# A change to a kernel

A Trainium2 kernel in raw Bass. Each change is traced through the code before it is run; then its result is given, and at the end why.

## The inputs

From the reference program:

~~~python
kernel_name = 'mk_gnn_resnorm_d4_gnn_r8_ad32a9'
~~~

The reference program's inputs, by name, type and shape:

~~~text
x: float32 [6250, 256]
src: int32 [100000]
dst: int32 [100000]
edge_type_8: int32 [100000]
L0_gnn_weight: float32 [8, 256, 256]
L0_gnn_h_bias: float32 [256]
L0_gnn_loop_weight: float32 [256, 256]
L1_gnn_W_l: float32 [256, 256]
L1_gnn_b_l: float32 [256]
L1_gnn_W_r: float32 [256, 256]
L1_gnn_gamma: float32 [256]
L1_gnn_beta: float32 [256]
L2_gnn_W0: float32 [256, 256]
L2_gnn_al0: float32 [4, 64]
L2_gnn_ar0: float32 [4, 64]
L2_gnn_W1: float32 [256, 256]
L2_gnn_al1: float32 [4, 64]
L2_gnn_ar1: float32 [4, 64]
L2_gnn_W2: float32 [256, 256]
L2_gnn_al2: float32 [4, 64]
L2_gnn_ar2: float32 [4, 64]
L3_gnn_W: float32 [256, 256]
~~~

## The kernel

This version passes the check below. Parts that the changes do not touch are left out, as marked.

~~~python
import concourse.bass as bass
from concourse import mybir
from contextlib import ExitStack
FP = mybir.dt.float32
BF = mybir.dt.bfloat16
I32 = mybir.dt.int32
ALU = mybir.AluOpType
ACT = mybir.ActivationFunctionType
AX = mybir.AxisListType
P = 128
N = 6250
E = 100000
D = 256
# ... lines 14 to 16 left out
NB = -(-N // P)
NBA = NB + 1
NP = NB * P
LAST = N - (NB - 1) * P
T = -(-E // P)
TAIL = E - (T - 1) * P
CH = -(-T // P)
RING = 32
UG = 16
GV = 3
GRING = GV * UG
S = -(-(T + NB - 1) // RING) * RING
KG = S // UG
assert KG % GV == 1
SC = -(-(S + UG) // P)
SP_ = SC * P
RT = SC * P
# ... lines 34 to 37 left out
LN_EPS = 1e-5
BN_EPS = 1e-5
L2_EPS = 1e-12
HALF = 0.5 ** 0.5
# ... lines 42 to 58 stand in the diff
    whole = sum(UG - (len(BY_POOL) if q in SHARED else 0) for q in range(k))
    return whole + sum(1 for i in range(j + 1) if k not in SHARED or i not in BY_POOL)
def block_at(s):
    return next(i for i in range(NB) if s <= (i + 1) * E // (NB * P) + i or i == NB - 1)
def tile_by(s):
    return min(s - block_at(s), T - 1)
def done_by(i):
    return -(-(i + 1) * (T + NB - 1) // NB)
class Chain:
    def __init__(self, eng, sem, at=0):
        self.eng, self.sem, self.at, self.n = eng, sem, at, 0
# ... lines 70 to 74 left out
    def link(self, ins):
        self.done(ins)
        self.met()
# ... lines 78 to 80 left out
def build(nc, x, src, dst, etype, w_rel, h_bias, w_loop, w_l, b_l, w_r, gamma, beta,
# ... lines 82 to 84 left out
    def sb(name, shape, dt, c=None):
        return (c or ctx).enter_context(nc.sbuf_tensor(name, shape, dt))
    def sem(name):
        if name not in sems:
            sems[name] = nc.alloc_semaphore(name=name)
        return sems[name]
    tiles_gathered = nc.alloc_semaphore(name="tiles_gathered")
    waits_met = nc.alloc_semaphore(name="waits_met")
    def clear_sems():
        numbers = sorted(s.num for s in sems.values())
        with nc.Block() as block:
            @block.gpsimd
            def _(pool):
                while numbers:
                    lo = hi = numbers.pop(0)
                    while numbers and numbers[0] == hi + 1:
                        hi = numbers.pop(0)
# ... lines 102 to 108 left out
    block_of = sb("block_of", [1, S], I32)
    places = sb("places", [1, NBA, 2], I32)
    valid = sb("valid", [P, NBA], FP)
    first_tiles = sb("first_tiles", [P, TRING // 2], I32)
# ... lines 113 to 122 left out
    tables = [nc.dram_tensor(f"table{i}", (NB * P, W4 if i in (2, 3, 4) else D), FP, kind="Internal").ap()
              for i in range(1, 6)]
    near_dram = nc.dram_tensor("near_dram", (RT + 2, 2, FW), FP, kind="Internal").ap()
    index_dram = nc.dram_tensor("index_dram", (P, SP_), I32, kind="Internal").ap()
    src_dram = nc.dram_tensor("src_dram", (P, SP_), I32, kind="Internal").ap()
    mneg_dram = nc.dram_tensor("mneg_dram", (P, SP_), FP, kind="Internal").ap()
    first_index_dram = nc.dram_tensor("first_index_dram", (P, SP_), I32, kind="Internal").ap()
    slot_dram = nc.dram_tensor("slot_dram", (1, S), I32, kind="Internal").ap()
# ... lines 131 to 134 left out
    def steps_and_first_table():
# ... lines 136 to 139 left out
        f = sb("fields", [P, SC, 2, P], FP, c)
        rows_src, rows_tile = (sb(f"{q}_s", [P, SP_], I32, c) for q in ("rows_src", "rows_tile"))
        mneg = sb("mneg_s", [P, SP_], FP, c)
        g = sb("near", [P, SC, 2, FW], FP, c)
        g_step = sb("near_step", [P, SC, 2, FW - P // 2], FP, c)
        bits = sb("bits", [P, 7, SC], FP, c)
        dst_i, src_i, typ_i = (sb(f"{q}_i", [P, SC, P], I32, c) for q in ("dst", "src", "typ"))
        first, num, zero, shift, ids, key, rank, cnt, diag, below = (sb(q, [P, NB], FP, c) for q in (
            "first", "num", "zero", "shift", "ids", "key", "rank", "cnt", "diag", "below"))
# ... lines 149 to 151 left out
        thr_of = sb("thr_of", [P, 1], FP, c)
        inside = sb("inside", [P, 1], FP, c)
        edge_tile = sb("edge_tile", [P, 1], I32, c)
        step, blk, til, blk128, id_of, tile, slot_f, lane, cont_f = (sb(q, [P, SC], FP, c) for q in (
# ... lines 156 to 161 stand in the diff
        ind0 = sb("ind0", [P, SC, NB], FP, c)
        f_flat = f[:].rearrange("p c q e -> p (c q e)")
        marks16 = f_flat.bitcast(BF)[:, 0:2 * SP_].rearrange("p (c q e) -> p c q e", q=2, e=P)
        as_fp = lambda a: a[:].bitcast(FP)
# ... lines 166 to 173 left out
        d16 = sb("d16", [P, SC, P], BF, c)
        as_rows = lambda a, n: a[:].rearrange("p a b -> p (a b)")[:, n * SC * P:(n + 1) * SC * P].rearrange("p (c e) -> p c e", e=P)
# ... lines 176 to 178 left out
        whole = sb("whole", [P, 2, SC], FP, c)
# ... lines 180 to 193 left out
        rest = T - 1 - full * P
        e0 = full * P * P
        assert SC == CH
# ... lines 197 to 200 left out
        with nc.Block() as block:
            @block.gpsimd
            def _(pool):
# ... lines 204 to 226 left out
                def read_windows(k, index):
                    nc.gpsimd.indirect_dma_start(
                        out=g[:, k, :, :].rearrange("p f e -> p (f e)"), out_offset=None,
                        in_=near_dram.rearrange("q f e -> q (f e)"),
                        in_offset=bass.IndirectOffsetOnAxis(ap=index, axis=0)).then_inc(gth, 16)
# ... lines 232 to 239 left out
            def _(sp):
# ... lines 241 to 287 left out
            def _(dve):
# ... lines 289 to 312 left out
                ch.link(nc.vector.tensor_tensor(first[:], first[:], ps[7][:, 0:NB], ALU.add))
                nc.vector.tensor_scalar(num[:, NB - 1:NB], first[:, NB - 1:NB], -1.0, float(E), ALU.mult, ALU.add)
                ch.link(nc.vector.tensor_tensor(num[:, 0:NB - 1], first[:, 1:NB], first[:, 0:NB - 1], ALU.subtract))
# ... lines 316 to 327 left out
                ch.link(nc.vector.tensor_tensor(less[:], at_rank[:], by_inner(first), ALU.mult))
                ch.link(nc.vector.tensor_reduce(first[:], less[:], op=ALU.add, axis=AX.X))
                ch.link(nc.vector.tensor_scalar(place_f[:, :, 0], ordered[0:1, :], float(P), None, ALU.mult))
                ch.link(nc.vector.tensor_scalar(place_f[:, :, 1], place_f[:, :, 0], float(LAST), float(N - P + LAST),
                                                ALU.add, ALU.min))
                nc.vector.tensor_copy(places[:], place_f[:])
                ch.link(nc.vector.tensor_scalar(valid[:], ordered[:], float(P), iota_p[:], ALU.mult, ALU.add))
                ch.link(nc.vector.tensor_scalar(valid[:], valid[:], float(N), None, ALU.is_lt))
                ch.link(nc.vector.tensor_tensor_scan(bounds[:, 1], num[:], zero[:], 0.0, ALU.add, ALU.add))
                ch.link(nc.vector.tensor_tensor(bounds[:, 0], bounds[:, 1], num[:], ALU.subtract))
                ch.link(nc.vector.scalar_tensor_tensor(out=shift[:], in0=ids[:], scalar=float(-P), in1=first[:], op0=ALU.mult,
                                                       op1=ALU.add))
                ch.link(nc.vector.tensor_tensor(shift[:], shift[:], bounds[:, 0], ALU.subtract))
# ... lines 341 to 345 left out
                nc.vector.tensor_tensor(ind[:], ends_at[:, 1].unsqueeze(1).to_broadcast([P, SC, NB]),
                                        step[:].unsqueeze(2).to_broadcast([P, SC, NB]), ALU.is_le)
                ch.link(nc.vector.tensor_tensor(ind0[:], ends_at[:, 0].unsqueeze(1).to_broadcast([P, SC, NB]),
                                                step[:].unsqueeze(2).to_broadcast([P, SC, NB]), ALU.is_le))
                nc.vector.tensor_reduce(blk[:], ind[:], op=ALU.add, axis=AX.X)
                ch.link(nc.vector.tensor_tensor(ind0[:], ind0[:], ind[:], ALU.subtract))
                ch.link(nc.vector.tensor_tensor(ind[:], ind0[:], shift[:].unsqueeze(1).to_broadcast([P, SC, NB]), ALU.mult))
                ch.link(nc.vector.tensor_reduce(til[:], ind[:], op=ALU.add, axis=AX.X))
                ch.link(nc.vector.scalar_tensor_tensor(out=til[:], in0=step[:], scalar=float(P), in1=til[:], op0=ALU.mult,
                                                       op1=ALU.add))
                ch.link(nc.vector.tensor_scalar(odd[:], til[:], 1.0 / P, float(P - 1) / P + (1.0 - P) / (2.0 * P), ALU.mult, ALU.add))
# ... lines 357 to 359 left out
                ch.link(nc.vector.scalar_tensor_tensor(out=odd[:], in0=odd[:], scalar=float(-P), in1=til[:], op0=ALU.mult,
                                                       op1=ALU.add))
                ch.link(nc.vector.tensor_scalar(odd[:], odd[:], float(P - 1), None, ALU.add))
                for b in range(7):
                    half = float(P >> (b + 1))
                    ch.link(nc.vector.tensor_scalar(bits[:, b], odd[:], half, None, ALU.is_ge))
                    ch.link(nc.vector.scalar_tensor_tensor(out=odd[:], in0=bits[:, b], scalar=-half, in1=odd[:], op0=ALU.mult,
                                                           op1=ALU.add))
                nc.vector.tensor_tensor(tile[:], step[:], blk[:], ALU.subtract)
                ch.link(nc.vector.tensor_scalar(lane[:], blk[:], -1.0, iota_p[:], ALU.mult, ALU.add))
                def quotient(to, a, n):
# ... lines 371 to 391 stand in the diff
                ch.link(nc.vector.tensor_scalar(blk128[:], id_of[:], float(P), None, ALU.mult))
                ch = Chain(dve, sem("rows_chain"))
                dve.wait_ge(gth, 16 * (SC + 1))
                n = FW
                for b in range(7):
                    half = P >> (b + 1)
                    n -= half
                    ch.link(nc.vector.tensor_tensor(g_step[:, :, :, 0:n], g[:, :, :, half:half + n], g[:, :, :, 0:n], ALU.subtract))
                    for k in range(SC):
# ... lines 401 to 409 left out
                ch.link(nc.vector.scalar_tensor_tensor(out=ms, in0=mr, scalar=float(-NP), in1=row_w, op0=ALU.mult, op1=ALU.add))
                ch.link(nc.vector.tensor_tensor(dd, dst_w, blk128[:].unsqueeze(2).to_broadcast([P, SC, P]), ALU.subtract))
                ch.link(nc.vector.tensor_scalar(ok, dd, 0.0, None, ALU.is_ge))
                ch.link(nc.vector.scalar_tensor_tensor(out=ok, in0=dd, scalar=float(P), in1=ok,
# ... lines 414 to 422 left out
                nc.vector.tensor_tensor(cont_f[:], ok[:, :, 0:1].rearrange("p c o -> p (c o)"),
                                        starts[:, :, 0:1].rearrange("p c o -> p (c o)"), ALU.subtract)
# ... lines 425 to 429 left out
                for k in range(SC):
                    col = slice(k * P, (k + 1) * P)
                    if k == SC - 1:
                        nc.vector.tensor_scalar(joins[:, 0], iota_f[:], lane[:, k:k + 1], None, ALU.is_equal).then_inc(marked, 1)
                    else:
                        nc.vector.tensor_scalar(joins[:, 0], iota_f[:], lane[:, k:k + 1], None, ALU.is_equal)
                        nc.vector.tensor_scalar(joins[:, 1], iota_f[:], float(-P), lane[:, k + 1:k + 2], ALU.add,
# ... lines 437 to 443 left out
                    if k == 0:
                        nc.vector.tensor_copy(first_tiles[:], ps[7][:, 0:TRING // 2])
# ... lines 446 to 450 left out
                dve.wait_ge(copied, SC)
                dve.wait_ge(rows_copied, SC)
                nc.vector.tensor_copy(cont[:], crow.rearrange("o (k u) -> o u k", u=UG)[:, 0])
                nc.vector.tensor_copy(slot_of[:], srow[:, 0:S])
                nc.vector.tensor_copy(block_of[:], brow[:, 0:S]).then_inc(packed, 1)
            @block.scalar
            def _(act):
# ... lines 458 to 473 left out
            def _(pe):
# ... lines 475 to 490 left out
                def turn_steps(k):
# ... lines 492 to 496 left out
                    for j, a in enumerate((dd[:, k, :], mrow[:, k, :], ms[:, k, :])):
                        nc.tensor.transpose(ps[6][:, j * P:(j + 1) * P], a, ident[:])
                    nc.tensor.transpose(ps[6][0:1, 3 * P:4 * P], cont_f[:, k:k + 1], ident[:])
                    for j, a in enumerate((ms, mr)):
                        to = ps[7][:, j * P:(j + 1) * P]
                        nc.tensor.matmul(to, a[:, k, :], joins[:, 0], start=True, stop=k == SC - 1)
                        if k < SC - 1:
# ... lines 504 to 506 left out
                def turn_rows(k):
                    pe.wait_ge(copied, k + 1)
                    nc.tensor.transpose(ps[6][0:1, 0:P], blk[:, k:k + 1], ident[:])
                    nc.tensor.transpose(ps[6][0:1, P:2 * P], slot_f[:, k:k + 1], ident[:]).then_inc(turned_rows, 1)
# ... lines 511 to 513 left out
                for i in range(NB):
# ... lines 515 to 518 left out
                    elif 0 <= i - TURNS_AT < 2 * SC:
# ... lines 520 to 533 left out
    why_place = "make_steps places blocks at their first rows, and their last rows inside the output"
    def place_of(eng, i, what, top):
        r = eng.value_load(places[0:1, i, what:what + 1] if isinstance(i, int) else
                           places[0:1, bass.ds(i, 1), what:what + 1].rearrange("a o w -> a (o w)"), min_val=0, max_val=top)
        return nc.s_assert_within(r, 0, top, skip_runtime_bounds_check_because=why_place)
    slot_full = [nc.alloc_semaphore(name=f"slot_full{j}") for j in range(max(GRING, TRING))]
    used = [0] * len(slot_full)
    def gather_rows(pool, rows, width, table, index, step_done, ring):
        pool.sem_inc(step_done, ring)
        for n in range(S):
            if n % UG == UG - 1 and n // UG in OWN_BATCHES:
                continue
            if n >= ring:
                pool.wait_ge(step_done, n + 1)
            nc.gpsimd.indirect_dma_start(
                out=rows[:, n % ring, 0:width], out_offset=None, in_=table,
                in_offset=bass.IndirectOffsetOnAxis(ap=index[:, n:n + 1], axis=0),
            ).then_inc(slot_full[n % ring], 16)
    U8 = 8
# ... lines 553 to 559 stand in the diff
            if u in starts:
                return starts[u], (m - u) * U8 + j
        return None, None
    def aggregate(name, table, index, slots, with_deg, after, clear, fetch=False):
# ... lines 564 to 570 stand in the diff
        own_from = index_dram if fetch else first_index_dram
        hot = sb(f"hot_{name}", [P, nbuf, u8, P], FP, c)
        hot_ready, step_done, added, counted = (sem(f"{q}_{name}") for q in ("hot", "step", "added", "counted"))
        ones_set = sem(f"ones_{name}")
        index_in, slots_in = (sem(f"{q}_{name}") for q in ("index_in", "slots_in"))
        base = list(used)
        for j in range(TRING):
            used[j] += sum(1 for t in BY_POOL_TILES if place_in_ring(t) % TRING == j)
        count = ps[7][:, 0:P]
        after.added, after.banks = added, banks
        with nc.Block() as block:
            @block.gpsimd
            def _(pool):
                if with_deg:
                    nc.gpsimd.memset(rows[:, :, D:D + 1], 1.0).then_inc(ones_set, 1)
                for t in BY_POOL_TILES:
                    n = place_in_ring(t)
                    if fetch and t == TRING // 2:
                        pool.wait_ge(index_in, 16)
                    if n >= TRING:
                        pool.wait_ge(step_done, min(BY_POOL_TILES[n - TRING] + NB, S))
                    at = (first_tiles if fetch and t < TRING // 2 else index)[:, t:t + 1]
                    nc.gpsimd.indirect_dma_start(
                        out=rows[:, n % TRING, 0:D], out_offset=None, in_=table,
                        in_offset=bass.IndirectOffsetOnAxis(ap=at, axis=0),
                    ).then_inc(slot_full[n % TRING], 16)
            @block.sync
            def _(sp):
                if fetch:
                    half = TRING // 2
                    sp.dma_start(slots[:], slot_dram).then_inc(slots_in, 16)
                    sp.dma_start(index[:, half:SP_], index_dram[:, half:SP_]).then_inc(index_in, 16)
                after.sp_first(sp)
                regs = [sp.alloc_register(f"own{j}_{name}") for j in range(8)]
                def own_tile(i):
                    return OWN_EVERY * (i + 1) - 1
                def ask_index(i):
                    t = own_tile(i)
                    sp.dma_start(own_index[:, i % 2], own_from[:, t:t + 1].rearrange("p o -> o p"),
                                 allow_slow_non_contiguous=True).then_inc(own_in[i % 2], 16)
                ask_index(0)
                ask_index(1)
                for i in range(OWN):
                    if i >= 2:
                        sp.wait_ge(step_done, min(own_tile(i - 2) + NB, S))
                    sp.wait_ge(own_in[i % 2], 16 * (i // 2 + 1))
                    for lane in range(0, P, 8):
                        sp.load(regs, own_index[0:1, i % 2, lane:lane + 8])
                        for j, r in enumerate(regs):
                            row = nc.s_assert_within(sp.snap(r), 0, last_row, skip_runtime_bounds_check_because=why_row)
                            sp.dma_start(rows[lane + j:lane + j + 1, TRING + i % 2, 0:D],
                                         table[bass.ds(row, 1), :]).then_inc(own_full[i % 2], 16)
                    if i + 2 < OWN:
                        ask_index(i + 2)
            @block.vector
            def _(dve):
# ... lines 627 to 632 left out
                after.dve_first(dve)
                regs = [dve.alloc_register(f"block{j}_{name}") for j in range(4)]
                def one_hots(m):
                    if m >= nbuf:
                        dve.wait_ge(step_done, (m - nbuf + 1) * u8)
# ... lines 638 to 641 left out
                def accs(q):
                    dve.load(regs, block_of[0:1, q * 4:q * 4 + 4])
                    views = [agg[:, bass.ds(nc.s_assert_within(dve.snap(r), 0, NB, skip_runtime_bounds_check_because=why), 1),
                                 0:width].rearrange("p o w -> p (o w)") for r in regs]
                    for a in views:
                        dve.lower_ap(a)
                    return views
                def accumulate(n, acc):
                    dve.wait_ge(step_done, n + 1)
                    dve.wait_ge(added, banks + n)
                    nc.vector.tensor_tensor(acc, acc, ps[n % banks][:, 0:width], ALU.add).then_inc(added, 1)
                one_hots(0)
                for m in range(UNITS):
                    if m + 1 < UNITS:
                        one_hots(m + 1)
                    for j in range(u8):
# ... lines 658 to 660 left out
                        if i is not None:
                            after.dve(dve, i, at)
                        accumulate(m * u8 + j, acc[j % 4])
                for at in range(2 * u8):
                    after.dve(dve, NB - 1, at)
# ... lines 666 to 673 stand in the diff
                if with_deg:
                    pe.wait_ge(ones_set, 1)
                after.pe_first(pe)
                if fetch:
                    pe.wait_ge(slots_in, 16)
# ... lines 679 to 685 stand in the diff
                    return views
                landed, ahead = 0, rows_of(0)
                for m in range(UNITS):
                    pe.wait_ge(hot_ready, m + 1)
                    for j in range(u8):
                        n = m * u8 + j
                        i, at = follower(m, j)
                        if i is not None:
                            after.pe(pe, i, at)
                        if n % 4 == 0:
# ... lines 696 to 702 stand in the diff
                                u, turn = place_in_ring(landed) % TRING, place_in_ring(landed) // TRING
                                pe.wait_ge(slot_full[u], 16 * (base[u] + turn + 1))
                            landed += 1
                        nc.tensor.matmul(ps[n % banks][:, 0:width], hot[:, m % nbuf, j, :], mine[n % 4],
                                         start=True, stop=True).then_inc(step_done, 1)
                        if n % 4 == 2 and n + 2 < S:
                            ahead = rows_of(n // 4 + 1)
                for at in range(2 * u8):
                    after.pe(pe, NB - 1, at)
        c.close()
    G = 5
    def load(name, pairs):
        s = sem(f"load_{name}")
        with nc.Block() as block:
            @block.sync
            def _(sp):
                for out_, in_ in pairs:
                    sp.dma_start(out_, in_).then_inc(s, 16)
                sp.wait_ge(s, 16 * len(pairs))
# ... lines 722 to 724 left out
    class AfterA0:
# ... lines 726 to 746 left out
        def load_x(self, act, i):
            u = i % 2
            act.dma_start(self.xi[0:LAST, u, :], x[bass.ds(place_of(act, i, 0, (NB - 1) * P), LAST), :]).then_inc(self.x_in[u], 16)
            act.dma_start(self.xi[LAST:P, u, :], x[bass.ds(place_of(act, i, 1, N - P + LAST), P - LAST), :]).then_inc(self.x_in[u], 16)
# ... lines 751 to 754 left out
        def act_first(self, act):
            for n, a in enumerate((w_loop, w_l, w_r)):
                act.dma_start(self.w[:, n], w_view(a)).then_inc(self.weights, 16)
            act.dma_start(self.bias[:], h_bias.partition_broadcast(P)).then_inc(self.weights, 16)
            act.dma_start(self.bl[:], b_l.partition_broadcast(P)).then_inc(self.weights, 16)
            self.load_x(act, 0)
            self.load_x(act, 1)
            self.act_x(act, 0)
# ... lines 763 to 775 stand in the diff
            if i >= 2:
                act.wait_ge(self.ob_out[u], 16 * (i // 2))
            nc.scalar.copy(self.ob[:, u], ps[5][:, 0:D]).then_inc(self.ob_full, 1)
            act.wait_ge(self.ob_full, i + 1)
# ... lines 780 to 785 stand in the diff
        def dve(self, dve, i, at):
            sums, here = agg[:, i, 0:D], cur[:, i, :]
            if at == 0:
                dve.wait_ge(self.loop_done, i + 1)
                dve.wait_ge(self.x_in[i % 2], 32 * (i // 2 + 1))
# ... lines 791 to 812 left out
            elif at == 7:
                dve.wait_ge(self.inverse, i + 1)
                nc.vector.tensor_scalar(here, here, self.mv[:, 0:1], self.rstd[:], ALU.subtract,
# ... lines 816 to 860 left out
    class AfterA1:
# ... lines 862 to 896 left out
        def logit_weights(self, dve, q):
# ... lines 898 to 900 left out
                dve.wait_ge(self.in_heads, 3)
            nc.vector.tensor_tensor(self.t[:], w_g0[:, :, 0:D], self.av[:, q:q + 1, :].to_broadcast([P, 2, D]),
                                    ALU.mult).then_inc(self.in_heads, 1)
            dve.wait_ge(self.in_heads, 3 * q + 1)
# ... lines 905 to 911 stand in the diff
            nc.scalar.activation(self.squares[:, i % 2], agg[:, i, 0:D], ACT.Square,
# ... lines 913 to 920 stand in the diff
            a = agg[:, i, 0:D]
            if at == 0 and i == 0:
                nc.vector.tensor_scalar(self.less[:], valid[:], -1.0, None, ALU.mult).then_inc(self.less_made, 1)
            elif at in (1, 2) and i == 2:
# ... lines 925 to 963 left out
    class Layer1End:
# ... lines 965 to 967 left out
        def dve(self, dve):
# ... lines 969 to 972 left out
            ch.link(nc.vector.tensor_tensor(var[:], var[:], self.sq[:], ALU.subtract))
# ... lines 974 to 979 left out
        def act(self, act):
            act.wait_ge(self.chain, 4)
            nc.scalar.activation(self.var[:], self.var[:], ACT.Sqrt, bias=eps[:]).then_inc(self.rooted, 1)
    def heads(a):
        return a.rearrange("p (h w) -> p h w", h=H)
    def first_gat_table(c, w):
# ... lines 986 to 1001 left out
        with nc.Block() as block:
            @block.gpsimd
            def _(pool):
                nc.gpsimd.memset(er_all[:, NB:NBA, :], 0.0).then_inc(cleared, 1)
            @block.vector
            def _(dve):
# ... lines 1008 to 1044 left out
            def _(act):
# ... lines 1046 to 1075 left out
            def _(pe):
# ... lines 1077 to 1094 left out
            def _(sp):
# ... lines 1096 to 1111 left out
    def next_attention(n):
        class BesideGat:
# ... lines 1114 to 1131 left out
            def weigh(self, dve, at):
                q, part = divmod(at, 2)
# ... lines 1134 to 1144 left out
            def dve(self, dve, k, at):
# ... lines 1146 to 1166 left out
                elif at == 7:
                    dve.wait_ge(self.weighed, i + 1)
                    if n == 0:
                        if i == 0:
                            dve.wait_ge(self.moved, 16)
                        nc.vector.tensor_tensor(cur[:, i, :], self.part[:], cur[:, i, :], ALU.add).then_inc(self.joined, 1)
# ... lines 1173 to 1175 left out
            def turn(self, pe, i):
# ... lines 1177 to 1211 left out
            def act(self, act, k, at):
                if at == 7 and BATCH_OF.get(k - 1) is not None:
                    self.copy_out(act, BATCH_OF[k - 1])
                elif at == UG and BATCH_OF.get(k) is not None:
                    self.copy_xt(act, BATCH_OF[k])
# ... lines 1217 to 1239 left out
    class BesideLast:
# ... lines 1241 to 1306 left out
        def roots(self, act, g):
            of = self.group(g)
            act.wait_ge(self.spread, of.stop)
            nc.scalar.activation(self.root[:, of], self.mv[:, of, 1:2].rearrange("p b o -> p (b o)"), ACT.Sqrt,
                                 bias=eps[:]).then_inc(self.rooted, 1)
        def turn(self, pe, j, bank):
# ... lines 1313 to 1344 left out
        def act(self, act, k, at):
            i, before = BATCH_OF.get(k), BATCH_OF.get(k - 1)
            if at == 3 and before is not None and before % LAG == LAG - 1:
                self.roots(act, before // LAG)
            elif at == 7 and before is not None and before >= LAG:
                self.copy_out(act, before - LAG, slot_bank)
            elif at == UG and i is not None and i >= LAG:
                self.copy_xt(act, i - LAG, slot_bank)
# ... lines 1353 to 1371 left out
        def pe_last(self, pe):
            pe.wait_ge(self.added, self.banks + S)
# ... lines 1374 to 1379 left out
        def act_last(self, act):
            first = self.rest[0]
# ... lines 1382 to 1395 left out
    def aggregate_gat(name, table, beside, of_kind):
        c = ExitStack()
        rows = sb(f"rows_{name}", [P, GRING, W4], FP, c)
# ... lines 1399 to 1416 left out
        own = sb(f"own_{name}", [P, 2, W4], FP, c)
# ... lines 1418 to 1424 left out
        (step_done, added, hot_ready, hott_ready, el_ready, elt_done, ends_ready, rows_in, ends_copied, carried, flat_ready,
         init_ready, init_read, fwd2_done, scans_done, topt_done, er_done, er_read, z_summed, z_leaky, z_less, z_ready,
         ex_ready, weights_in, am_ready, fac_done, fac_read, rescaled, scaled, counted, borders,
         rest) = (sem(f"{q}_{name}") for q in names)
# ... lines 1429 to 1436 left out
        after = of_kind(c, added, banks, moved)
        R4 = UG * H
        count, lane = ps[7][:, 0:P], ps[7][:, P:P + 1]
# ... lines 1440 to 1456 left out
        def ahead(eng, regs, q, view):
            eng.load(regs, block_of[0:1, q * 4:q * 4 + 4])
            views = [view(nc.s_assert_within(eng.snap(r), 0, NB, skip_runtime_bounds_check_because=why)) for r in regs]
# ... lines 1460 to 1462 left out
        with nc.Block() as block:
            @block.gpsimd
            def _(pool):
# ... lines 1466 to 1473 left out
            def _(sp):
# ... lines 1475 to 1489 left out
                regs = [sp.alloc_register(f"own{j}_{name}") for j in range(8)]
                def ask_index(i):
                    t = own_step(i)
                    sp.dma_start(own_index[:], src_dram[:, t:t + 1].rearrange("p o -> o p"),
                                 allow_slow_non_contiguous=True).then_inc(own_in, 16)
                def own_rows(i, lo, hi):
                    if lo == 0:
                        if i >= 2:
                            sp.wait_ge(step_done, GRING + own_step(i - 2) + 1)
                        sp.wait_ge(own_in, 16 * (i + 1))
                    for lane in range(lo, hi, 8):
                        sp.load(regs, own_index[0:1, lane:lane + 8])
                        for j, r in enumerate(regs):
                            row = nc.s_assert_within(sp.snap(r), 0, table.shape[0] - 1,
                                                     skip_runtime_bounds_check_because=why_row)
                            sp.dma_start(own[lane + j:lane + j + 1, i % 2, :],
                                         table[bass.ds(row, 1), :]).then_inc(own_full[i % 2], 16)
# ... lines 1507 to 1509 left out
                behind = GV + 2
# ... lines 1511 to 1519 left out
            def _(dve):
                nc.vector.memset(whole[:], -BIG).then_inc(borders, 1)
                part = lambda q: er3[:, :, :, q:q + 1].rearrange("p b h o -> p b (h o)")
                nc.vector.tensor_copy(part(0), er_all[:]).then_inc(er_parts, 1)
# ... lines 1524 to 1526 left out
                nc.vector.tensor_tensor(er_rest, er_all[:], part(0), ALU.subtract).then_inc(er_parts, 1)
                dve.wait_ge(er_parts, 2)
                nc.vector.tensor_copy(part(1), er_rest).then_inc(er_parts, 1)
                dve.wait_ge(er_parts, 3)
                nc.vector.tensor_tensor(er_rest, er_rest, part(1), ALU.subtract).then_inc(er_parts, 1)
                dve.wait_ge(er_parts, 4)
                nc.vector.tensor_copy(part(2), er_rest).then_inc(er_parts, 1)
# ... lines 1534 to 1539 left out
                def one_hots(k, part):
                    if k:
                        dve.wait_ge(step_done, GRING + (k - 1) * UG + half * (part + 1))
# ... lines 1543 to 1610 left out
                def logits(k):
# ... lines 1612 to 1619 left out
                    nc.vector.tensor_tensor(z[:, 0], z[:, 0], z[:, 1], ALU.subtract).then_inc(z_less, 1)
# ... lines 1621 to 1636 left out
                def accumulate(k, j, acc):
# ... lines 1638 to 1640 left out
                    dve.wait_ge(step_done, GRING + k * UG + j + 1)
# ... lines 1642 to 1645 left out
                regs = [dve.alloc_register(f"block{j}_{name}") for j in range(4)]
# ... lines 1647 to 1660 left out
                for k in range(KG):
# ... lines 1662 to 1697 left out
                    for j in range(13, 16):
                        accumulate(k, j, acc[j - 12])
                        if j == 14 and n:
                            first = accs(n, 0)
# ... lines 1702 to 1704 left out
            def _(act):
# ... lines 1706 to 1730 left out
            def _(pe):
                def turn(k):
# ... lines 1733 to 1766 left out
                def sums(k, lo, hi):
                    for j in range(lo, hi):
# ... lines 1769 to 1779 left out
                        nc.tensor.matmul(ps[j % banks][:, 0:W4], hot[:, j, :], step_rows(k, j),
                                         start=True, stop=True).then_inc(step_done, 1)
                regs = [pe.alloc_register(f"block{j}_{name}") for j in range(4)]
# ... lines 1783 to 1792 left out
                for k in range(KG):
                    n = k + 1 if k + 1 < KG else None
                    sums(k, 0, 1)
                    if n:
                        turn(n)
# ... lines 1798 to 1820 left out
                after.pe_last(pe)
# ... lines 1822 to 1833 left out
    def layer3():
        c = ExitStack()
        again = (sb("rows_tile_a5", [P, SP_], I32, c), sb("slot_of_a5", [1, S], I32, c))
        aggregate("a5", tables[4], *again, False, AfterA5(c), True, fetch=True)
        c.close()
    class AfterA5:
# ... lines 1840 to 1847 left out
                "joined", "stats", "spread", "rooted", "inverse", "normed", "tail_out"))
        def sp_first(self, sp):
            pass
        def dve_first(self, dve):
# ... lines 1852 to 1867 stand in the diff
        def dve(self, dve, i, at):
            here = cur[:, i, :]
            if at == 0:
                dve.wait_ge(self.added, self.banks + done_by(i))
# ... lines 1872 to 1882 left out
            elif at == 6:
# ... lines 1884 to 1886 left out
                nc.vector.tensor_scalar(self.ob[:, i % 2], here, self.mv[:, 0:1], self.rstd[:], ALU.subtract,
# ... lines 1888 to 1893 left out
    row0 = c_row0.enter_context(nc.sbuf_tensor("row0", [P, SP_], I32, side="right"))
    slot_of = c_row0.enter_context(nc.sbuf_tensor("slot_of", [1, S], I32, side="right"))
# ... lines 1896 to 1907 left out
    again = (sb("rows_tile_a1", [P, SP_], I32, c), sb("slot_of_a1", [1, S], I32, c))
# ... lines 1909 to 1913 left out
    rows_src = sb("rows_src", [P, SP_], I32)
# ... lines 1915 to 1943 left out
~~~

## The check

Each version is built for the chip and then run in the instruction-level simulator with its race detector on. The run must end, and the outputs must be finite and agree with the reference within bounds. A version can fail by a data race, a semaphore race, a deadlock, NaN or inf, wrong values, a read of memory that it has not written, or a refusal by the build. The simulator fills memory that was never written with NaN and refuses most reads of bytes that still belong to an earlier tile.

## Change 1, to the kernel above

~~~diff
--- before.py
+++ after.py
@@ -42,17 +42,24 @@
 ROUND = 1.5 * 2.0 ** 23
 COUNT_AT, EDGES_AT, TURNS_AT, ROWS_AFTER, WHOLE_AFTER = 4, 7, 22, 23, 38
 FW = 2 * P + 2
-TRING = 60
+TRING = 57
 OWN_EVERY = 60
 OWN = T // OWN_EVERY
-def is_own(t):
+ACT_EVERY, ACT_SHIFT = 112, 2
+BY_ACT = (T + ACT_SHIFT) // ACT_EVERY
+BLOCK_ROWS = 24
+def is_sp(t):
     return t % OWN_EVERY == OWN_EVERY - 1
+def is_act(t):
+    return (t + ACT_SHIFT) % ACT_EVERY == ACT_EVERY - 1
+def act_tile(i):
+    return ACT_EVERY * (i + 1) - 1 - ACT_SHIFT
 def place_in_ring(t):
-    return t - t // OWN_EVERY
+    return t - t // OWN_EVERY - (t + ACT_SHIFT) // ACT_EVERY
 OWN_BATCHES = tuple(range(4, KG - 2, 5))
 def own_step(i):
     return UG * OWN_BATCHES[i] + UG - 1
-BY_POOL_TILES = [t for t in range(T) if not is_own(t)]
+BY_POOL_TILES = [t for t in range(T) if not is_sp(t) and not is_act(t)]
 SHARED = (KG - 2, KG - 1)
 BY_POOL = (1, 3, 4, 6, 7, 9, 10, 12, 13, 15)
 def weighed_by_act(k, j):
@@ -156,6 +163,7 @@
             "step", "blk", "til", "blk128", "id_of", "tile", "slot_f", "lane", "cont_f"))
         odd = sb("odd", [P, SC], FP, c)
         turn_of, own_of, parity = (sb(q, [P, SC], FP, c) for q in ("turn_of", "own_of", "parity"))
+        turn_act, act_of, place_act = (sb(q, [P, SC], FP, c) for q in ("turn_act", "act_of", "place_act"))
         joins = sb("joins", [P, 2, P], FP, c)
         til_i = sb("til_i", [P, SC], I32, c)
         ind = sb("ind", [P, SC, NB], FP, c)
@@ -371,21 +379,29 @@
                     ch.link(nc.vector.tensor_scalar(to[:], a[:], 1.0 / n, (1.0 - n) / (2.0 * n), ALU.mult, ALU.add))
                     ch.link(nc.vector.tensor_scalar(to[:], to[:], ROUND, None, ALU.add))
                     ch.link(nc.vector.tensor_scalar(to[:], to[:], -ROUND, None, ALU.add))
+                def own_place(turn, own, place, every, first):
+                    ch.link(nc.vector.scalar_tensor_tensor(out=own[:], in0=turn[:], scalar=float(-every), in1=own[:],
+                                                           op0=ALU.mult, op1=ALU.add))
+                    ch.link(nc.vector.tensor_scalar(own[:], own[:], float(every - 1), None, ALU.is_ge))
+                    quotient(place, turn, 2)
+                    ch.link(nc.vector.scalar_tensor_tensor(out=place[:], in0=place[:], scalar=-2.0, in1=turn[:],
+                                                           op0=ALU.mult, op1=ALU.add))
+                    ch.link(nc.vector.tensor_scalar(place[:], place[:], float(first), None, ALU.add))
+                ch.link(nc.vector.tensor_scalar(act_of[:], tile[:], float(ACT_SHIFT), None, ALU.add))
+                ch.link(nc.vector.tensor_copy(own_of[:], tile[:]))
                 quotient(turn_of, tile, OWN_EVERY)
-                ch.link(nc.vector.scalar_tensor_tensor(out=own_of[:], in0=turn_of[:], scalar=float(-OWN_EVERY), in1=tile[:],
-                                                       op0=ALU.mult, op1=ALU.add))
-                ch.link(nc.vector.tensor_scalar(own_of[:], own_of[:], float(OWN_EVERY - 1), None, ALU.is_ge))
-                quotient(parity, turn_of, 2)
-                ch.link(nc.vector.scalar_tensor_tensor(out=parity[:], in0=parity[:], scalar=-2.0, in1=turn_of[:],
-                                                       op0=ALU.mult, op1=ALU.add))
+                quotient(turn_act, act_of, ACT_EVERY)
+                own_place(turn_of, own_of, parity, OWN_EVERY, TRING)
+                own_place(turn_act, act_of, place_act, ACT_EVERY, TRING + 2)
                 ch.link(nc.vector.tensor_tensor(tile[:], tile[:], turn_of[:], ALU.subtract))
+                ch.link(nc.vector.tensor_tensor(tile[:], tile[:], turn_act[:], ALU.subtract))
                 quotient(slot_f, tile, TRING)
                 ch.link(nc.vector.scalar_tensor_tensor(out=slot_f[:], in0=slot_f[:], scalar=float(-TRING), in1=tile[:],
                                                        op0=ALU.mult, op1=ALU.add))
-                ch.link(nc.vector.scalar_tensor_tensor(out=parity[:], in0=parity[:], scalar=float(TRING), in1=slot_f[:],
-                                                       op0=ALU.add, op1=ALU.subtract))
-                ch.link(nc.vector.tensor_tensor(parity[:], parity[:], own_of[:], ALU.mult))
-                ch.link(nc.vector.tensor_tensor(slot_f[:], slot_f[:], parity[:], ALU.add))
+                for own, place in ((own_of, parity), (act_of, place_act)):
+                    ch.link(nc.vector.tensor_tensor(place[:], place[:], slot_f[:], ALU.subtract))
+                    ch.link(nc.vector.tensor_tensor(place[:], place[:], own[:], ALU.mult))
+                    ch.link(nc.vector.tensor_tensor(slot_f[:], slot_f[:], place[:], ALU.add))
                 ch.link(nc.vector.tensor_tensor(ind0[:], ind0[:], ordered[:, 0:NB].unsqueeze(1).to_broadcast([P, SC, NB]),
                                                 ALU.mult))
                 ch.link(nc.vector.tensor_reduce(id_of[:], ind0[:], op=ALU.add, axis=AX.X))
@@ -553,7 +569,7 @@
     UNITS = S // U8
     starts = {-(-done_by(i) // U8): i for i in range(NB)}
     why = "make_steps ranks the blocks from 0 to NB"
-    why_slot = "slots are numbers modulo TRING, or one of two behind them"
+    why_slot = "slots are numbers modulo TRING, or one of four behind them"
     why_row = "row numbers are made from src and etype as the gathers' are"
     def follower(m, j):
         for u in (m, m - 1):
@@ -564,7 +580,10 @@
         c = ExitStack()
         u8, nbuf, banks = U8, 2, 4
         width = D + 1 if with_deg else D
-        rows = sb(f"rows_{name}", [P, TRING + 2, width], FP, c)
+        rows = sb(f"rows_{name}", [P, TRING + 4, width], FP, c)
+        act_index = sb(f"act_index_{name}", [1, P], I32, c)
+        act_index_in = sem(f"act_index_in_{name}")
+        act_full = [sem(f"act_full_{name}{u}") for u in range(2)]
         own_index = sb(f"own_index_{name}", [1, 2, P], I32, c)
         own_in, own_full = ([sem(f"{q}_{name}{u}") for u in range(2)] for q in ("own_in", "own_full"))
         last_row = table.shape[0] - 1
@@ -666,8 +685,30 @@
             @block.scalar
             def _(act):
                 after.act_first(act)
+                regs = [act.alloc_register(f"by_act{j}_{name}") for j in range(8)]
+                def ask_index(i):
+                    t = act_tile(i)
+                    act.dma_start(act_index[:], own_from[:, t:t + 1].rearrange("p o -> o p"),
+                                  allow_slow_non_contiguous=True).then_inc(act_index_in, 16)
+                def rows_for(b, part, n):
+                    for r in range(b * BLOCK_ROWS + part, b * BLOCK_ROWS + part + n, 8):
+                        i, lane = r // P, r % P
+                        if i >= BY_ACT:
+                            return
+                        if lane == 0:
+                            if i >= 2:
+                                act.wait_ge(step_done, min(act_tile(i - 2) + NB, S))
+                            act.wait_ge(act_index_in, 16 * (i + 1))
+                        act.load(regs, act_index[0:1, lane:lane + 8])
+                        for j, q in enumerate(regs):
+                            row = nc.s_assert_within(act.snap(q), 0, last_row, skip_runtime_bounds_check_because=why_row)
+                            act.dma_start(rows[lane + j:lane + j + 1, TRING + 2 + i % 2, 0:D],
+                                          table[bass.ds(row, 1), :]).then_inc(act_full[i % 2], 16)
+                        if lane + 8 == P and i + 1 < BY_ACT:
+                            ask_index(i + 1)
+                ask_index(0)
                 for i in range(NB):
-                    after.act(act, i)
+                    after.act(act, i, rows_for)
                 after.act_last(act)
             @block.tensor
             def _(pe):
@@ -679,7 +720,7 @@
                 regs = [pe.alloc_register(f"slot{j}_{name}") for j in range(4)]
                 def rows_of(q):
                     pe.load(regs, slots[0:1, q * 4:q * 4 + 4])
-                    views = [rows[:, bass.ds(nc.s_assert_within(pe.snap(r), 0, TRING + 1, skip_runtime_bounds_check_because=why_slot), 1),
+                    views = [rows[:, bass.ds(nc.s_assert_within(pe.snap(r), 0, TRING + 3, skip_runtime_bounds_check_because=why_slot), 1),
                                   :].rearrange("p o w -> p (o w)") for r in regs]
                     for a in views:
                         pe.lower_ap(a)
@@ -696,7 +737,10 @@
                             mine = ahead
                         pe.wait_ge(added, n + 1)
                         while landed <= tile_by(n):
-                            if is_own(landed):
+                            if is_act(landed):
+                                i = landed // ACT_EVERY
+                                pe.wait_ge(act_full[i % 2], 16 * P * (i // 2 + 1))
+                            elif is_sp(landed):
                                 i = landed // OWN_EVERY
                                 pe.wait_ge(own_full[i % 2], 16 * P * (i // 2 + 1))
                             else:
@@ -763,13 +807,14 @@
         def act_x(self, act, i):
             act.wait_ge(self.x_turned, i + 1)
             nc.scalar.copy(self.xt[:, 0].rearrange("p h e -> p (h e)"), ps[4][:, 0:2 * P]).then_inc(self.xt_x, 1)
-        def act(self, act, i):
+        def act(self, act, i, rows_for):
             u = i % 2
             act.wait_ge(self.spread, i + 1)
             nc.scalar.activation(self.root[:], self.mv[:, 1:2], ACT.Sqrt, bias=eps[:]).then_inc(self.rooted, 1)
             if i + 2 < NB:
                 act.wait_ge(self.mixed, i + 1)
                 self.load_x(act, i + 2)
+            rows_for(i, 0, 8)
             act.wait_ge(self.turned, i + 1)
             nc.scalar.copy(self.xt[:, 1].rearrange("p h e -> p (h e)"), ps[4][:, 0:2 * P]).then_inc(self.xt_c, 1)
             act.wait_ge(self.l_done, i + 1)
@@ -780,6 +825,7 @@
             act.dma_start(tables[0][bass.ds(place_of(act, i, 0, (NB - 1) * P), P), :], self.ob[:, u]).then_inc(self.ob_out[u], 16)
             if i + 1 < NB:
                 self.act_x(act, i + 1)
+            rows_for(i, 8, 16)
         def act_last(self, act):
             for u in range(2):
                 act.wait_ge(self.ob_out[u], 16 * ((NB + 1 - u) // 2))
@@ -905,7 +951,7 @@
             for k in range(2):
                 nc.vector.tensor_reduce(w_g0[:, k, D + q * H:D + (q + 1) * H], heads(self.t[:, k, :]), op=ALU.add,
                                         axis=AX.X).then_inc(self.in_heads, 1)
-        def act(self, act, i):
+        def act(self, act, i, rows_for):
             act.wait_ge(self.added, self.banks + done_by(i))
             if i >= 2:
                 act.wait_ge(self.sq_summed, i - 1)
@@ -913,8 +959,10 @@
                                  accum_out=self.ss[:, i:i + 1]).then_inc(self.squared, 1)
             act.wait_ge(self.squared, i + 1)
             nc.scalar.sqrt(self.length[:, 0:1], self.ss[:, i:i + 1]).then_inc(self.rooted, 1)
+            rows_for(i, 0, 16)
             act.wait_ge(self.centred, i + 1)
             nc.scalar.square(self.squares[:, i % 2], agg[:, i, 0:D]).then_inc(self.sq, 1)
+            rows_for(i, 16, 8)
         def act_last(self, act):
             pass
         def dve(self, dve, i, at):
@@ -1852,16 +1900,18 @@
             pass
         def act_first(self, act):
             pass
-        def act(self, act, i):
+        def act(self, act, i, rows_for):
             u = i % 2
             act.wait_ge(self.spread, i + 1)
             nc.scalar.activation(self.root[:], self.mv[:, 1:2], ACT.Sqrt, bias=eps[:]).then_inc(self.rooted, 1)
             act.wait_ge(self.normed, i + 1)
             act.dma_start(out[bass.ds(place_of(act, i, 1, N - P + LAST), P - LAST), :],
                           self.ob[LAST:P, u]).then_inc(self.tail_out, 16)
+            rows_for(i, 0, 8)
             act.wait_ge(self.tail_out, 16 * (i + 1))
             act.dma_start(out[bass.ds(place_of(act, i, 0, (NB - 1) * P), LAST), :],
                           self.ob[0:LAST, u]).then_inc(self.out[u], 16)
+            rows_for(i, 8, 16)
         def act_last(self, act):
             for u in range(2):
                 act.wait_ge(self.out[u], 16 * ((NB + 1 - u) // 2))
~~~

### Trace

**Step 1. The diff, hunk by hunk.**
- Constants: `TRING` 60 to 57; `ACT_EVERY`, `ACT_SHIFT`, `BY_ACT`, `BLOCK_ROWS`, `is_act` and `act_tile` are new; `place_in_ring` and `BY_POOL_TILES` leave out a second kind of tile.
- Three new [P, SC] buffers: `turn_act`, `act_of`, `place_act`.
- The slot arithmetic on the vector engine is redone through `own_place`.
- - `rows` now has `TRING + 4` slots; `act_index`, `act_index_in` and `act_full` are new.
- The scalar block gets `rows_for`, which fetches 24 rows per block.
- Tensor block: the slot bound becomes `TRING + 3`, and a wait on `act_full` is added.
- `AfterA0`, `AfterA1` and `AfterA5` call `rows_for` inside `act`.

**Step 2. Numbers.** NB = 49, T = 782, S = 832, SC = 7, SP_ = 896, OWN = 13. T + NB - 1 = 830. BY_ACT = 784 // 112 = 7. `act_tile` gives 109, 221, 333, 445, 557, 669, 781.

**Step 3. Can a tile be both kinds?** `is_sp` needs t % 60 = 59, so t % 4 = 3. `is_act` needs t % 112 = 109, so t % 4 = 1. The sets are disjoint. At t = 109, `(t + 2) // 112` is 0, and at 110 it is 1, so pool places stay consecutive, 0 to 761.

**Step 4. Do the computed slots match the writers?** For tile 221, `act_of` = 223, `turn_act` = 1, remainder 111, so the flag is 1. `place_act` = 1 + 59 = 60. The writer uses `TRING + 2 + i % 2` = 60. For tile 781, turn is 6 and the slot 59, again the writer's. The reader's `landed // ACT_EVERY` gives 1 and 6. `quotient` by 112 keeps a margin of 1/224 around the rounding point, ample in fp32. Each new vector op goes through `ch.link`, and `own_of` and `act_of` are written before they are read. Whether another engine waits on a fixed count of that chain is in left-out lines.

**Step 5. Space.** `rows` goes from 62 slots to 61, a saving of 1024 or 1028 bytes per partition; `act_index` costs 512. The aggregates shrink. The step phase gains three buffers of 28 bytes per partition; its total cannot be formed here.

**Step 6. Does `act_index` get overwritten too early?** There is one buffer. `ask_index(i + 1)` is issued only after the load of lanes 120 to 127, whose registers already feed the eight row DMAs before it on that sequencer. Reads wait on `act_index_in` at 16 * (i + 1), with one index DMA in flight. This closes.

**Step 7. Is the tile there in time for the tensor engine?** Tile 109 is first awaited where `tile_by(s)` = 109: `block_at(115)` is 6, so s = 115. Row 127 belongs to block 5, rows 120 to 127, in its first part in all three classes. `done_by(5)` = 102, so unit 13, steps 104 to 119. Step 115 is at = 11. The first part follows `spread` and `mixed` in `AfterA0`, and `normed` in `AfterA5`, which belongs around at = 6. Their producing lines are partly left out, but nothing printed puts them after 11. Later tiles are fetched with growing lead: 24 rows per block against about 17 steps per block.

**Step 8. Can that lead run into the two-slot limit?** `rows_for` has `act.wait_ge(step_done, min(act_tile(i - 2) + NB, S))` at lane 0 when i >= 2. This wait stands on the scalar queue, ahead of the next block's work.
- i = 2: r = 256, block 10, wait for 109 + 49 = 158. Block 10 starts at unit 24, step 192. Already met.
- i = 3: r = 384, block 16, wait for 270. `done_by(16)` = 288. Met.
- i = 4: r = 512, block 21, wait for 382. `done_by(21)` = ceil(22 * 830 / 49) = 373, unit 47, steps 376 to 391. The wait reaches into the block's own steps. In `AfterA0` r = 512 is in the second part, at the end of `act(21)`. Step 381 needs `added` at 382, so accumulations through 377, which is at = 1 of block 21. Nothing of block 22 is needed, since it starts at unit 49. It passes.
- i = 5: r = 640, block 26 (rows 624 to 647), offset 16, within `rows_for(i, 8, 16)` at the end of `act(26)`. The wait is for 445 + 49 = 494.

**Step 9. Can step_done reach 494 while the scalar engine stands in act(26)?** `done_by(26)` = ceil(22410 / 49) = 458, unit 58, steps 464 to 479. `done_by(27)` = ceil(23240 / 49) = 475, unit 60, steps 480 to 495. So block 27's stages stand before step 494.

On the vector engine, `after.dve(dve, i, at)` precedes `accumulate(m * u8 + j, ...)`. At step 487, at = 7 of block 27, `AfterA0.dve` does `dve.wait_ge(self.inverse, i + 1)`, that is 28, and then uses `self.rstd[:]`. The root behind it is `self.root`, written by `nc.scalar.activation(self.root[:], self.mv[:, 1:2], ACT.Sqrt, ...).then_inc(self.rooted, 1)` at the top of `act(27)`. The line that makes the inverse is left out; the name, `rstd` and the printed square root leave it no other printed source.

`act(27)` cannot begin before `act(26)` ends. The vector engine therefore stops before `accumulate(487)`, or earlier if the inverse is awaited sooner. At most accumulations 0 to 486 have run, so `added` is at most 4 + 487 = 491 (`accumulate` waits for `banks + n`, with banks = 4).

The tensor engine does `pe.wait_ge(added, n + 1)`. Step 490 passes with 491, and step 491 needs 492. `step_done` stops at 491 or below. The scalar engine waits for 494. The circle is closed: scalar waits for tensor, tensor for vector, vector for scalar.

**Step 10. Does any freedom of schedule undo it?** The Trainium skill's architecture page says that each engine has its own instruction stream and that engines meet only through semaphores. So the scalar wait cannot be passed over in its own stream, and no DMA timing moves these counts. The other users of `step_done`, pool and sync, only wait on it. The shortfall of three steps is fixed by constants.

**Step 11. The remaining places.** i = 6 has r = 768, block 32, waiting for 557 + 49 = 606, while block 32's stages stand at steps 560 to 575: the same circle, wider. `AfterA5` has the same shape, since its square root for block 27 also stands behind `rows_for(26, 8, 16)`. Tile 781, the partial tile, is now read by plain row loads; its padding indices come from left-out lines. `first_tiles` shrinks to 28 columns, and `t == TRING // 2` is tile 28, a pool tile, so the index wait is still met there.

**Step 12. Weighing.** The slot arithmetic, ring places, space and index buffer hold on the printed lines. The fault met first is in the first aggregation. The scalar engine runs ahead in its row quota, reaches tile 669's first row in block 26, and waits there for 494 steps, while at most 491 can finish without its own square root for block 27. This holds on every schedule. The forecast is a hang; the only reservation is the unprinted line from `root` to `inverse`.

Verdict before the run: it deadlocks (chance of passing: 4 in 100).

### Result

The version deadlocked.

~~~text
DeadlockException: Deadlock detected!
simulate(): machine quiescent with 6 timeline(s) still parked — deadlock:
  Core 0: ACT waits for PE, PE waits for DVE, DVE waits for ACT.
  Core 0: ACT is stuck at I-33741 (EventSemaphore, just before kernel.py:702): step_a0 (Sem232) is 489 and must be >= 494. PE I-42765 (Matmult, kernel.py:750) would add 1, but comes 4 instructions after I-42760, where PE is stuck; 342 more instructions would add to it.
  Core 0: PE is stuck at I-42760 (EventSemaphore, just before kernel.py:893): normed_a0 (Sem215) is 27 and must be >= 28. DVE I-23247 (TensorScalarPtr, kernel.py:861) would add 1, but comes 3 instructions after I-23242, where DVE is stuck; 21 more instructions would add to it.
  Core 0: DVE is stuck at I-23242 (Reciprocal, kernel.py:858): rooted_a0 (Sem213) is 27 and must be >= 28. ACT I-33800 (Activation, kernel.py:813) would add 1, but comes 18 instructions after I-33741, where ACT is stuck; 21 more instructions would add to it.
  Core 0: SP is stuck at I-13365 (EventSemaphore, just before kernel.py:637): step_a0 (Sem232) is 489 and must be >= 528. PE I-42765 (Matmult, kernel.py:750) would add 1, but comes 4 instructions after I-42760, where PE is stuck; 342 more instructions would add to it.
  Core 0: PL is stuck at I-4033 (RegisterMove, just before kernel.py:612): step_a0 (Sem232) is 489 and must be >= 490. PE I-42765 (Matmult, kernel.py:750) would add 1, but comes 4 instructions after I-42760, where PE is stuck; 342 more instructions would add to it.
~~~

## Trying a fix

Step 9 found this circle: ACT waits for step_a0 at 494, now 489; PE for normed_a0 28; DVE for rooted_a0 28. The 24-row quota starts tiles too early. A repair must start each tile only in a block reached after its slot is free, covering i = 6 as well.

~~~diff
--- before.py
+++ after.py
@@ -49,4 +49,5 @@
 BY_ACT = (T + ACT_SHIFT) // ACT_EVERY
 BLOCK_ROWS = 24
+TILE_BLOCKS = -(-P // BLOCK_ROWS)
 def is_sp(t):
     return t % OWN_EVERY == OWN_EVERY - 1
@@ -692,6 +693,6 @@
                                   allow_slow_non_contiguous=True).then_inc(act_index_in, 16)
                 def rows_for(b, part, n):
-                    for r in range(b * BLOCK_ROWS + part, b * BLOCK_ROWS + part + n, 8):
-                        i, lane = r // P, r % P
+                    i, at = b // TILE_BLOCKS, b % TILE_BLOCKS * BLOCK_ROWS + part
+                    for lane in range(at, min(at + n, P), 8):
                         if i >= BY_ACT:
                             return
~~~

Tiles now start in blocks 0, 6, 12, 18, 24, 30 and 36. The waits 158, 270, 382, 494 and 606 lie below the first stage steps 224, 328, 424, 528 and 632. Row 127 goes out in blocks 5, 11, 17, 23, 29, 35 and 41, before steps 115, 234, 353, 472, 591, 710 and 829. Space and semaphore totals stay. The risk is a fault in the later aggregations or the last partial tile, which the hang hid. Chance of passing: 80 in 100.

The patched version passed the check.

The run confirms that `TILE_BLOCKS` removes the circle and that the later aggregations and tile 781 pass the check; it was not run on a chip. The patch cures the fault and keeps the scalar engine's fetches. The "must" in the try is stricter than the rule: by step 8, i = 4 started in block 21 with a wait for 382 that fell inside the block's own steps, 376 to 391, and the failing run got past it. It gives up the even quota: every sixth block fetches 8 rows, and the last tile ends in block 41 instead of 37. Nothing printed asserts the margin, so new values of `ACT_EVERY` or `BLOCK_ROWS` need the same recount.

## Why change 1 failed

An engine may wait for a step only where that step can finish without work that stands later in the engine's own stream. Before the change the scalar block of `aggregate` fetched no table rows; the printed fetch loops with a slot wait stood on sync and pool.

The rule comes from the code and message. The Trainium skill's architecture page says engines have their own instruction streams and meet only through semaphores, so a chip would hang too (not run).

The trace in hindsight. The forecast was right; steps 8 and 9 decided it. Step 10 is false in "The shortfall of three steps is fixed by constants": three is the distance to step 9's upper bound of 491, and the run stopped at 489, five short. Step 9 closed the tensor engine's side through `added`; the message shows it stopped sooner, at `normed_a0`. Step 9 also rested on the left-out link from `root` to `inverse`; the Reciprocal waiting on `rooted_a0` settles it. Step 7's lead rested partly on left-out producers. Step 11's second circle, i = 6 in block 32, was never reached in the failing run; the patched version makes that wait for 606 in block 36, whose stages begin at step 632.

To carry over. When an engine that feeds a per-block pipeline also prefetches into a small ring, compare for each slot's reuse wait the awaited step with the first step that needs work standing after the wait in that engine's stream, be it of the same block or of the next; check the last trips, since a faster prefetch closes the gap gradually.
